# A change to a kernel

A Trainium2 kernel in raw Bass. Each change is traced through the code before it is run; then its result is given, and at the end why.

## The inputs

The reference program's inputs, by name, type and shape:

~~~text
x: float32 [2, 1024, 256]
ctx_1024: float32 [2, 77, 256]
L0_attn_Wq: float32 [256, 256]
L0_attn_bq: float32 [256]
L0_attn_Wk: float32 [256, 256]
L0_attn_bk: float32 [256]
L0_attn_Wv: float32 [256, 256]
L0_attn_bv: float32 [256]
L0_attn_q_scale: float32 [16]
L0_attn_q_bias: float32 [16]
L0_attn_k_scale: float32 [16]
L0_attn_k_bias: float32 [16]
L0_attn_v_scale: float32 [16]
L0_attn_v_bias: float32 [16]
L0_attn_Wo: float32 [256, 256]
L0_attn_bo: float32 [256]
L0_xattn_Wq: float32 [256, 256]
L0_xattn_bq: float32 [256]
L0_xattn_Wk: float32 [256, 256]
L0_xattn_bk: float32 [256]
L0_xattn_Wv: float32 [256, 256]
L0_xattn_bv: float32 [256]
L0_xattn_Wo: float32 [256, 256]
L0_xattn_bo: float32 [256]
L0_ffn_router_w: float32 [8, 256]
L0_ffn_router_b: float32 [8]
L0_ffn_expert_w: float32 [8, 256, 256]
L0_ffn_expert_b: float32 [8, 256]
L1_attn_qkv_w: float32 [256, 768]
L1_attn_qkv_b: float32 [768]
L1_attn_out_w: float32 [256, 256]
L1_attn_out_b: float32 [256]
L1_xattn_Wq: float32 [256, 256]
L1_xattn_bq: float32 [256]
L1_xattn_Wk: float32 [256, 256]
L1_xattn_bk: float32 [256]
L1_xattn_Wv: float32 [256, 256]
L1_xattn_bv: float32 [256]
L1_xattn_gamma: float32 [256]
L1_xattn_beta: float32 [256]
L1_ffn_Wr: float32 [256, 8]
L1_ffn_br: float32 [8]
L1_ffn_W1: float32 [8, 256, 1024]
L1_ffn_b1: float32 [8, 1024]
L1_ffn_W2: float32 [8, 1024, 256]
L1_ffn_b2: float32 [8, 256]
~~~

## The kernel

This version passes the check below. Parts that the changes do not touch are left out, as marked.

~~~python
from contextlib import ExitStack
import concourse.bass as bass
from concourse import mybir
F32 = mybir.dt.float32
BF16 = mybir.dt.bfloat16
I32 = mybir.dt.int32
U32 = mybir.dt.uint32
ALU = mybir.AluOpType
ACT = mybir.ActivationFunctionType
AX = mybir.AxisListType
P = 128
B, S, D = 2, 1024, 256
KD = D // P
NH, HD = 16, 16
T = B * S // P
TB = T // B
C = 77
E, F = 8, 1024
KF = F // P
BANK = 512
G = 4
NG = NH // G
NU = B * NG
SLOT = 32
# ... lines 25 to 32 left out
SCALE = HD ** -0.5
TOPK = 32
LOWEST = -3.0e38
# ... lines 36 to 42 left out
    def f32(self, n):
        a = self.at
        self.at += n
        assert self.at <= self.size, (self.at, self.size)
        return self.arena[:, a:a + n]
    def bf16(self, n):
        return self.f32((n + 1) // 2).bitcast(BF16)
def fills(causal):
    out = []
    for i in range(TB):
        keys = (i + 1) * P if causal else S
        for k in range(0, keys, BANK):
            out.append((i, k // BANK, min(BANK, keys - k)))
    return out
def build(nc, a, out):
# ... lines 58 to 64 stand in the diff
            return sems[name]
        SIZE = 53200
        arena = ctx.enter_context(nc.sbuf_tensor("arena", [P, SIZE], F32))
        PS = ctx.enter_context(nc.psum_tensor("banks", [P, 8, BANK], F32))
        R = Region(arena, SIZE)
        def scratch(name, shape, dt=F32):
            return nc.dram_tensor(name, shape, dt, kind="Internal").ap()
        parts_dram = [scratch(f"parts{l}", [2, NPART, B * D, S], BF16) for l in range(2)]
        v_dram = [scratch(f"v{l}", [NU, P, TB, G * SLOT]) for l in range(2)]
        o_dram = [scratch(f"o{l}", [B * D, S]) for l in range(2)]
# ... lines 75 to 80 left out
        hT = R.f32(KD * B * S).rearrange("p (k n) -> p k n", k=KD)
        ident = R.f32(P)
# ... lines 83 to 90 left out
        std = R.f32(T)
        rstd = R.f32(T)
# ... lines 93 to 99 stand in the diff
        b_out = [R.f32(D) for _ in range(2)]
        b_qk1 = R.f32(4)
        ln_scale = R.f32(3 * HD).rearrange("p (s d) -> p s d", s=3)
        ln_bias = R.f32(3 * HD).rearrange("p (s d) -> p s d", s=3)
        cmean = R.f32(9 * NH)
        xb_out = R.f32(D)
        gamma, beta = R.f32(D), R.f32(D)
        xq_b = [R.f32(KD) for _ in range(2)]
# ... lines 108 to 120 stand in the diff
                        ("L0_xattn_Wq", 0), ("L1_xattn_Wq", 1), ("L0_xattn_Wo", 0)]
# ... lines 122 to 128 stand in the diff
            ZW = 2048
            zero_tile = R.f32(ZW)
            tmp = R.f32(P)
            @block.sync
            def _(sp):
                def load(dst, src, name):
                    sp.dma_start(dst, src).then_inc(sem(name), 16)
                for b in range(B):
                    for t in range(0, TB, 4):
                        load(x[:, b * TB + t:b * TB + t + 4, :],
# ... lines 139 to 166 left out
                for l in range(2):
                    rows = xs_dram[l].rearrange("(p r) d -> p (r d)", p=P)
                    for n0 in range(0, NS * D, ZW):
                        w = min(ZW, NS * D - n0)
                        sp.dma_start(rows[:, n0:n0 + w], zero_tile[:, 0:w]).then_inc(sem("xs_clear"), 16)
            @block.gpsimd
            def _(pool):
                pool.memset(zero_tile, 0.0).then_inc(sem("zeroed"), 1)
                pool.memset(tmp, 0.0).then_inc(sem("const"), 1)
# ... lines 176 to 185 stand in the diff
                          allow_small_or_imprecise_dtypes=True).then_inc(sem("const"), 1)
                pool.wait_ge(sem("const"), 10)
                pool.affine_select(out=ident, in_=tmp, compare_op=ALU.not_equal, fill=1.0, base=0,
                                   pattern=[[-1, P]], channel_multiplier=1).then_inc(sem("const"), 1)
                pool.affine_select(out=hmask, in_=hmask, compare_op=ALU.is_ge, fill=0.0, base=0,
                                   pattern=[[-HD, 8]], channel_multiplier=1).then_inc(sem("const"), 1)
                pool.affine_select(out=upper, in_=onesb, compare_op=ALU.is_gt, fill=0.0, base=0,
                                   pattern=[[1, P]], channel_multiplier=-1).then_inc(sem("const"), 1)
                pool.affine_select(out=future, in_=tmp, compare_op=ALU.is_ge, fill=MASKED, base=0,
# ... lines 195 to 206 stand in the diff
            @block.vector
            def _(dve):
                dve.wait_ge(sem("w0_in"), W0_IN)
                flat = w_qkv[0].rearrange("p k (h d) -> p (k h) d", d=HD)
                dve.tensor_reduce(cmean, flat, AX.X, ALU.add).then_inc(sem("centre"), 1)
                dve.wait_ge(sem("centre"), 1)
                dve.tensor_scalar(cmean, cmean, 1.0 / HD, None, ALU.mult).then_inc(sem("centre"), 1)
                dve.wait_ge(sem("centre"), 2)
                dve.tensor_tensor(flat, flat, cmean.unsqueeze(2).to_broadcast([P, 9 * NH, HD]),
                                  ALU.subtract).then_inc(sem("centre"), 1)
            @block.tensor
            def _(pe):
                pe.wait_ge(sem("const"), CONST)
                pe.wait_ge(sem("xw_in"), XW_IN)
                for n in range(len(xw_names)):
                    if n >= 2:
                        pe.wait_ge(sem("xwT"), n - 1)
# ... lines 224 to 234 left out
                pe.wait_ge(sem("xwT"), len(xw_names))
# ... lines 236 to 256 left out
            def _(dve):
                dve.wait_ge(sem("const"), CONST)
                for n in range(len(xw_names)):
                    dve.wait_ge(sem("xwT_ps"), n + 1)
                    src = PS[:, n % 2, 0:KD * D].rearrange("p (k n) -> p k n", k=KD)
                    if n < 4:
                        dve.tensor_copy(xw_t[n], src).then_inc(sem("xwT"), 1)
# ... lines 264 to 270 stand in the diff
                for l in range(2):
                    for half in range(KD):
                        dve.wait_ge(sem("kt_ps"), n + 1)
                        if n:
                            dve.wait_ge(sem("kblk"), n * B)
                        dve.tensor_scalar(kt_raw[:, 0, :], PS[:, 3 + n % 2, 0:B * C], xk_b[l][:, half:half + 1], None,
                                          ALU.add).then_inc(sem("kt"), 1)
# ... lines 278 to 280 left out
                                              hmask.unsqueeze(2).to_broadcast([P, 8, C]), ALU.mult).then_inc(sem("kblk"), 1)
                        n += 1
                n = 0
                for l in range(2):
                    for b in range(B):
                        dve.wait_ge(sem("vx_ps"), n + 1)
                        if n:
                            dve.wait_ge(sem("xv"), n)
                        dst = xv[l][0:C, b, :, 0:HD]
                        dve.tensor_tensor(vx_raw[0:C], PS[0:C, 5 + n % 2, 0:D], xv_b[l][0:C], ALU.add).then_inc(sem("vx"), 1)
                        dve.wait_ge(sem("vx"), n + 1)
                        if l == 1:
                            dve.tensor_tensor(vx_mask[0:C], vx_raw[0:C], vx_raw[0:C], ALU.is_equal).then_inc(sem("vxm"), 1)
                            dve.wait_ge(sem("vxm"), b + 1)
                            dve.copy_predicated(dst, vx_mask[0:C].rearrange("p (h d) -> p h d", h=NH),
                                                vx_raw[0:C].rearrange("p (h d) -> p h d", h=NH)).then_inc(sem("xv"), 1)
                        else:
# ... lines 298 to 313 stand in the diff
                dve.wait_ge(sem(x_sem), x_val)
                for t in range(T):
# ... lines 316 to 320 left out
                dve.tensor_scalar(std, mv[:, :, 1], LN_EPS, None, ALU.add).then_inc(sem(s + "_var"), 1)
# ... lines 322 to 326 left out
                                      ALU.mult).then_inc(sem(s + "_h"), 1)
            @block.scalar
            def _(act):
                act.wait_ge(sem(s + "_var"), 1)
                act.activation(std, std, ACT.Sqrt).then_inc(sem(s + "_std"), 1)
                for t in range(T):
                    act.wait_ge(sem(s + "_tr"), t + 1)
                    act.copy(hT[:, :, t * P:(t + 1) * P],
                             PS[:, 6 + t % 2, 0:KD * P].rearrange("p (k n) -> p k n", k=KD)).then_inc(sem(s + "_hT"), 1)
            @block.tensor
            def _(pe):
                pe.wait_ge(sem("const"), CONST)
                for t in range(T):
                    pe.wait_ge(sem(s + "_h"), t + 1)
                    if t >= 2:
                        pe.wait_ge(sem(s + "_hT"), t - 1)
                    for k in range(KD):
                        mm = pe.transpose(PS[:, 6 + t % 2, k * P:(k + 1) * P], h[:, t, k * P:(k + 1) * P], ident)
                    mm.then_inc(sem(s + "_tr"), 1)
        def add_bias(block, s, bias, wsem, wval):
            @block.gpsimd
            def _(pool):
                pool.wait_ge(sem(s + "_h"), T)
                pool.wait_ge(sem(wsem), wval)
                pool.tensor_tensor(x, x, bias.unsqueeze(1).to_broadcast([P, T, D]), ALU.add).then_inc(sem(s + "_xb"), 1)
        def split_chunks(s, R_parts, u_bufs, source, dest):
            def act_part(act, i):
                if i < 16:
                    ps, bias, ready, val = source(i)
                    act.wait_ge(sem(ready), val)
                    if i >= 3:
# ... lines 358 to 364 stand in the diff
                    act.activation(dest(i - 1, 1), src, ACT.Identity).then_inc(sem(s + "_s2"), 1)
            def pool_part(pool, i):
                if i < 16:
                    pool.wait_ge(sem(s + "_s1"), i + 1)
                    pool.tensor_tensor(u_bufs[i % 3], u_bufs[i % 3], dest(i, 0), ALU.subtract).then_inc(sem(s + "_r1"), 1)
                if i >= 1 and i - 1 < 16:
                    pool.wait_ge(sem(s + "_s2"), i)
                    pool.wait_ge(sem(s + "_r1"), i)
                    pool.tensor_tensor(dest(i - 1, 2), u_bufs[(i - 1) % 3], dest(i - 1, 1), ALU.subtract).then_inc(sem(s + "_s3"), 1)
# ... lines 374 to 376 left out
            sp.wait_ge(sem(s + "_s1"), 8 * (b + 1))
# ... lines 378 to 383 left out
        def qkv0(block):
# ... lines 385 to 395 left out
            def dest(i, n):
                return parts[i // TB][:, n, :, (i % TB) * P:(i % TB + 1) * P]
# ... lines 398 to 414 left out
                        pe.wait_ge(sem(s + "_n"), t + 1)
                        if t >= 2:
                            pe.wait_ge(sem(s + "_s1"), t - 1)
# ... lines 418 to 442 left out
                        dve.reciprocal(ss[t % 4], ss[t % 4]).then_inc(sem(s + "_rs"), 1)
            @block.scalar
            def _(act):
                for i in range(T):
                    act.wait_ge(sem(s + "_var"), i + 1)
                    act.activation(ss[i % 4], ss[i % 4], ACT.Sqrt).then_inc(sem(s + "_std"), 1)
                    if i >= 4:
                        act_split(act, i - 4)
                for i in range(T - 4, T + 1):
                    act_split(act, i)
# ... lines 453 to 459 left out
                    pool.wait_ge(sem(s + "_rs"), t + 1)
# ... lines 461 to 466 left out
                                       ALU.add).then_inc(sem(s + "_n"), 1)
# ... lines 468 to 484 left out
            def _(sp):
                for t in range(T):
                    sp.wait_ge(sem(s + "_v"), t + 1)
                    b = t // TB
                    sp.dma_start(v_dram[0][b * NG:(b + 1) * NG, :, t % TB, :].rearrange("g p n -> p g n"),
                                 vt[t % 2].rearrange("p (g j) s -> p g (j s)", g=NG)).then_inc(sem(f"{s}_vst{t % 2}"), 16)
                    if t == TB + 5:
                        store_parts(sp, s, 0, 0, parts)
                store_parts(sp, s, 0, 1, parts)
        def qkv1(block):
# ... lines 495 to 499 left out
            def where(i):
                b, m, half = i // 8, (i % 8) // 2, i % 2
                return b, m, half
            def source(i):
                b, m, half = where(i)
                return PS[:, 4 + i % 2, :], b_qk1[:, m:m + 1], s + "_ps", i + 1
            def dest(i, n):
                b, m, half = where(i)
                return parts[b][:, n, m, half * BANK:(half + 1) * BANK]
# ... lines 509 to 511 left out
                pe.wait_ge(sem("w_in"), W_IN)
# ... lines 513 to 516 left out
                        pe.wait_ge(sem(s + "_s1"), i - 1)
# ... lines 518 to 529 left out
            def _(act):
                act.wait_ge(sem("w_in"), W_IN)
                for i in range(17):
                    act_split(act, i)
            @block.gpsimd
            def _(pool):
                pool.wait_ge(sem("e0_x"), T)
                for v in vt:
                    pool.memset(v[:, :, HD:SLOT], 1.0).then_inc(sem(s + "_vpad"), 1)
                for i in range(17):
                    pool_split(pool, i)
            @block.vector
            def _(dve):
                dve.wait_ge(sem("w_in"), W_IN)
# ... lines 544 to 553 left out
            def _(sp):
                for t in range(T):
                    sp.wait_ge(sem(s + "_v"), t + 1)
                    b = t // TB
                    sp.dma_start(v_dram[1][b * NG:(b + 1) * NG, :, t % TB, :].rearrange("g p n -> p g n"),
                                 vt[t % 2].rearrange("p (g j) s -> p g (j s)", g=NG)).then_inc(sem(f"{s}_vst{t % 2}"), 16)
                for b in range(B):
                    store_parts(sp, s, 1, b, parts)
        def attention(block, l, causal):
# ... lines 563 to 659 left out
            def pv(pe, u, r, kt):
# ... lines 661 to 664 left out
                for bank in range(2):
                    c0, c1 = max(lo, bank * BANK), (bank + 1) * BANK
# ... lines 667 to 675 left out
                pe.wait_ge(sem("const"), CONST)
# ... lines 677 to 706 left out
            def _(act):
                def unit(u):
                    for st in range(STEPS):
# ... lines 710 to 716 left out
                        act.activation(prob[st % PR][:, lo:S], score[st % 2][:, lo:S], ACT.Exp,
                                       scale=SCALE).then_inc(sem(s + "_exp"), 1)
# ... lines 719 to 722 left out
            def _(dve):
# ... lines 724 to 731 left out
                def maxima(u):
                    for f in range(NF):
                        j, i, kb, w = unit_fills[f]
# ... lines 735 to 761 left out
        def project(block, l):
            s, at, lns = f"p{l}", f"a{l}", ("ln0", "ln3")[l]
# ... lines 764 to 772 left out
                sp.dma_start(OT, o_dram[l].rearrange("(c p) t -> p c t", p=P)).then_inc(sem(s + "_ot"), 16)
# ... lines 774 to 785 left out
                dve.wait_ge(sem(s + "_ot"), 16)
# ... lines 787 to 791 left out
                    dve.wait_ge(sem(s + "_y"), t + 1)
                    dve.tensor_tensor(x[:, t, :], x[:, t, :], PS[:, t % 2, 0:D], ALU.add).then_inc(sem(s + "_x"), 1)
            @block.tensor
            def _(pe):
                for t in range(T):
# ... lines 797 to 800 left out
                    if t == 0:
                        pe.wait_ge(sem("w_in"), W_IN)
                    for k in range(KD):
                        mm = pe.matmul(PS[:, t % 2, 0:D], OT[:, b * KD + k, (t % TB) * P:(t % TB + 1) * P],
                                       w_out[l][:, k, :], start=(k == 0), stop=(k == KD - 1))
                    mm.then_inc(sem(s + "_y"), 1)
# ... lines 807 to 1002 stand in the diff
                                     z_dram[b].rearrange("h t p d -> (h t p d)").rearrange("(t p d) -> p t d", t=TB, p=P)
                                     ).then_inc(sem(f"{s}_z{b}"), 16)
                @block.vector
                def _(dve):
                    for b in range(B):
                        dve.wait_ge(sem(f"{s}_z{b}"), 16)
                        for t in range(b * TB, (b + 1) * TB):
                            dve.tensor_tensor(h[:, t, :], h[:, t, :], z[:, t, :], ALU.add).then_inc(sem(s + "_hz"), 1)
# ... lines 1011 to 1028 left out
                def _(act):
                    act.wait_ge(sem(s + "_var2"), 1)
                    act.activation(std, std, ACT.Sqrt).then_inc(sem(s + "_std2"), 1)
                @block.gpsimd
                def _(pool):
                    for t in range(T):
                        pool.wait_ge(sem(s + "_n2"), t + 1)
                        pool.tensor_tensor(h[:, t, :], h[:, t, :], gamma, ALU.mult).then_inc(sem(s + "_g2"), 1)
                        pool.wait_ge(sem(s + "_g2"), t + 1)
                        pool.tensor_tensor(h[:, t, :], h[:, t, :], beta, ALU.add).then_inc(sem(s + "_gb"), 1)
        def moe(block, l, free_sem, free_val):
            s, lns = f"e{l}", ("ln2", "ln5")[l]
# ... lines 1041 to 1140 left out
                def _(act):
                    for e in range(E):
                        act.wait_ge(sem(s + "_wep"), e + 1)
                        act.copy(WeT[:, e * KD * D:(e + 1) * KD * D], PS[:, 4 + e % 2, :]).then_inc(sem(s + "_weT"), 1)
            @block.scalar
            def _(act):
                act.wait_ge(sem(s + "_ld"), 1)
                act.activation(tb, ta, ACT.Exp).then_inc(sem(s + "_le"), 1)
# ... lines 1149 to 1221 left out
            def _(pool):
                pool.wait_ge(sem(s + "_pos"), 1)
                pool.wait_ge(sem("xs_clear"), 16 * 2 * -(-NS * D // 2048))
                pool.wait_ge(sem(lns + "_h"), T)
                for t in range(T):
                    pool.indirect_dma_start(
                        out=xs_dram[l], out_offset=bass.IndirectOffsetOnAxis(ap=posi[:, t:t + 1], axis=0),
# ... lines 1229 to 1231 left out
                for t in range(T):
                    if t >= NY:
                        pool.wait_ge(sem(s + "_x"), t - NY + 1)
# ... lines 1235 to 1243 stand in the diff
                with eng.Fori(1, NS // 2) as i:
                    body(eng, i * 2, 0, 2, i)
                    body(eng, i * 2 + 1, 1, 3, i)
                body(eng, NS - 1, 0, 2, NS // 2)
# ... lines 1248 to 1267 left out
            def _(pe):
# ... lines 1269 to 1274 left out
                def body(pe, st, r, used, n):
# ... lines 1276 to 1284 left out
                    if not big:
                        if used > 1:
                            pe.wait_ge(sem(s + "_yb"), st - 1)
                        ps = PS[:, 2 + r, 0:D]
                        for k in range(KD):
                            pe.matmul(ps, xsT[r][:, k, :], WeT[:, bass.ds(e * (KD * D) + k * D, D)], start=(k == 0), stop=False)
                        pe.matmul(ps, onesb[0:NPART, :], b1[:, bass.ds(e * D, D)], start=False, stop=True).then_inc(sem(s + "_y"), 1)
# ... lines 1292 to 1294 left out
                    for half in range(2):
                        ps = PS[:, 2 + half, :]
# ... lines 1297 to 1310 left out
                    ps = PS[:, 6, 0:D]
                    for k in range(KF):
                        pe.matmul(ps, h1T[0][:, k, :], W2[:, bass.ds(e * (KF * D) + k * D, D)], start=(k == 0), stop=False)
                    pe.matmul(ps, onesb[0:NPART, :], b2[:, bass.ds(e * D, D)], start=False, stop=True).then_inc(sem(s + "_y"), 1)
                tiles(pe, body)
            @block.scalar
            def _(act):
                def body(act, st, r, used, n):
# ... lines 1319 to 1323 left out
                    act.wait_ge(sem(s + "_y"), st + 1)
# ... lines 1325 to 1329 left out
            def _(dve):
                if big:
                    def body(dve, st, r, used, n):
                        dve.wait_ge(sem(s + "_h1tp"), st + 1)
                        dve.tensor_copy(h1T[0].rearrange("p (a k) n -> p a (k n)", a=2), PS[:, 4:6, :]).then_inc(sem(s + "_h1T"), 1)
                    tiles(dve, body)
                for t in range(T):
                    dve.wait_ge(sem(f"{s}_yg{t % NY}"), 16 * (t // NY + 1))
                    dve.scalar_tensor_tensor(out=x[:, t, :], in0=yg[t % NY], scalar=gate[:, t:t + 1], in1=x[:, t, :],
                                             op0=ALU.mult, op1=ALU.add).then_inc(sem(s + "_x"), 1)
# ... lines 1340 to 1364 left out
            def _(sp):
                for t in range(T):
                    sp.wait_ge(sem("e1_x"), t + 1)
                    sp.dma_start(out[t // TB, (t % TB) * P:(t % TB + 1) * P, :], x[:, t, :]).then_inc(sem("out"), 16)
                sp.wait_ge(sem("out"), 16 * T)
# ... lines 1370 to 1384 left out
~~~

## The check

Each version is built for the chip and then run in the instruction-level simulator with its race detector on. The run must end, and the outputs must be finite and agree with the reference within bounds. A version can fail by a data race, a semaphore race, a deadlock, NaN or inf, wrong values, a read of memory that it has not written, or a refusal by the build. The simulator fills memory that was never written with NaN and refuses most reads of bytes that still belong to an earlier tile.

## Change 1, to the kernel above

~~~diff
--- before.py
+++ after.py
@@ -58,7 +58,7 @@
     ctx = ExitStack()
     with ctx:
         sems = {}
-        KEPT = ("const", "w_in", "xw_in", "kblk", "xv", "xwo", "xs_clear", "x_in", "out", "e0_x")
+        KEPT = ("const", "w_in", "xw_in", "kblk", "xv", "xs_clear", "x_in", "out", "e0_x")
         def sem(name):
             if name not in sems:
                 sems[name] = nc.alloc_semaphore(name)
@@ -93,7 +93,6 @@
         count = R.f32(32)
         order = R.f32(E)
         hmask = R.f32(8)
-        pick = R.f32(NG * D).rearrange("p (g n) -> p g n", g=NG)
         base_mark = R.at
         w_qkv = [R.f32(3 * 3 * D).rearrange("p (k n) -> p k n", k=3) for _ in range(2)]
         w_out = [R.f32(KD * D).rearrange("p (k n) -> p k n", k=KD) for _ in range(2)]
@@ -108,13 +107,13 @@
         xk_b = [R.f32(KD) for _ in range(2)]
         xv_b = [R.f32(D) for _ in range(2)]
         xwqT = [R.f32(KD * D).rearrange("p (k n) -> p k n", k=KD) for _ in range(2)]
-        xwo = R.f32(NG * D).rearrange("p (g n) -> p g n", g=NG)
+        xwo = R.f32(KD * D).rearrange("p (k n) -> p k n", k=KD)
         ctxT = R.f32(KD * B * C).rearrange("p (k n) -> p k n", k=KD)
         kblk = [R.f32(B * KD * 8 * C).rearrange("p (b k j c) -> p b k j c", b=B, k=KD, j=8) for _ in range(2)]
         xv = [R.f32(B * NH * SLOT).rearrange("p (b h s) -> p b h s", b=B, h=NH) for _ in range(2)]
         work_mark = R.at
         W0_IN, XW_IN, W_IN = 16 * 12, 16 * (8 + 2 * 5), 16 * 13
-        CONST = 33
+        CONST = 17
         def prepare(block):
             R.at = work_mark
             xw_names = [("L0_xattn_Wk", 0), ("L0_xattn_Wv", 0), ("L1_xattn_Wk", 1), ("L1_xattn_Wv", 1),
@@ -122,7 +121,6 @@
             xw_raw = [R.f32(KD * D).rearrange("p (k n) -> p k n", k=KD) for _ in xw_names]
             xw_t = [R.f32(KD * D).rearrange("p (k n) -> p k n", k=KD) for _ in range(4)]
             ctx_raw = R.f32(B * D).rearrange("p (b d) -> p b d", b=B)
-            ctx_wo = R.f32(KD * D).rearrange("p (k n) -> p k n", k=KD)
             kt_raw = R.f32(KD * B * C).rearrange("p (k n) -> p k n", k=KD)
             vx_raw = R.f32(D)
             vx_mask = R.f32(D).bitcast(I32)
@@ -176,10 +174,9 @@
                 pool.memset(onesf, 1.0).then_inc(sem("const"), 1)
                 pool.memset(onesb, 1.0).then_inc(sem("const"), 1)
                 pool.memset(hmask, 1.0).then_inc(sem("const"), 1)
-                pool.memset(pick.rearrange("p g n -> p (g n)"), 0.0).then_inc(sem("const"), 1)
-                pool.memset(xwo.rearrange("p g n -> p (g n)"), 0.0).then_inc(sem("const"), 1)
                 for l in range(2):
-                    pool.memset(xv[l].rearrange("p b h s -> p (b h s)"), 0.0).then_inc(sem("const"), 1)
+                    pool.memset(xv[l][:, :, :, 0:HD], 0.0).then_inc(sem("const"), 1)
+                    pool.memset(xv[l][:, :, :, HD:SLOT], 1.0).then_inc(sem("const"), 1)
                 pool.iota(count, pattern=[[1, 32]], base=0, channel_multiplier=0,
                           allow_small_or_imprecise_dtypes=True).then_inc(sem("const"), 1)
                 pool.iota(order, pattern=[[-1, E]], base=E, channel_multiplier=0,
@@ -195,12 +192,7 @@
                                    pattern=[[-1, P]], channel_multiplier=1).then_inc(sem("const"), 1)
                 pool.affine_select(out=futureT, in_=tmp, compare_op=ALU.is_ge, fill=MASKED, base=0,
                                    pattern=[[1, P]], channel_multiplier=-1).then_inc(sem("const"), 1)
-                for j in range(G):
-                    for g in range(NG):
-                        blk = pick[:, g, (g * G + j) * HD:(g * G + j + 1) * HD]
-                        pool.affine_select(out=blk, in_=blk, compare_op=ALU.not_equal, fill=1.0, base=-SLOT * j,
-                                           pattern=[[-1, HD]], channel_multiplier=1).then_inc(sem("const"), 1)
-                pool.wait_ge(sem("const"), 15 + 16)
+                pool.wait_ge(sem("const"), 15)
                 pool.affine_select(out=hmask, in_=hmask, compare_op=ALU.is_ge, fill=0.0, base=HD - 1,
                                    pattern=[[HD, 8]], channel_multiplier=-1).then_inc(sem("const"), 1)
                 pool.tensor_copy(identb, ident).then_inc(sem("const"), 1)
@@ -264,7 +256,7 @@
                     elif n < 6:
                         dve.tensor_copy(xwqT[n - 4], src).then_inc(sem("xwT"), 1)
                     else:
-                        dve.tensor_copy(ctx_wo, src).then_inc(sem("xwT"), 1)
+                        dve.tensor_copy(xwo, src).then_inc(sem("xwT"), 1)
                 dve.wait_ge(sem("ctxT_ps"), 1)
                 dve.tensor_copy(ctxT, PS[:, 2, 0:KD * B * C].rearrange("p (k n) -> p k n", k=KD)).then_inc(sem("ctxT"), 1)
                 n = 0
@@ -298,16 +290,6 @@
                             dve.tensor_copy(dst, vx_raw[0:C].rearrange("p (h d) -> p h d", h=NH)).then_inc(sem("xv"), 1)
                         n += 1
                 dve.wait_ge(sem("xv"), 2 * B)
-            wo_rows = scratch("wo_rows", [D, D])
-            @block.sync
-            def _(sp):
-                sp.wait_ge(sem("xwT"), len(xw_names))
-                sp.dma_start(wo_rows.rearrange("(k p) n -> p k n", p=P), ctx_wo).then_inc(sem("wo_st"), 16)
-                sp.wait_ge(sem("wo_st"), 16)
-                sp.wait_ge(sem("const"), CONST)
-                for j in range(G):
-                    src = wo_rows.rearrange("(g j d) n -> j d g n", g=NG, j=G)
-                    sp.dma_start(xwo[SLOT * j:SLOT * j + HD], src[j]).then_inc(sem("xwo"), 16)
         def ln(block, s, x_sem, x_val, transposed=True):
             @block.vector
             def _(dve):
@@ -358,7 +340,7 @@
                         act.wait_ge(sem(s + "_s3"), i - 2)
                     kw = {} if bias is None else {"bias": bias}
                     act.activation(u_bufs[i % 3], ps, ACT.Identity, **kw).then_inc(sem(s + "_u"), 1)
-                    act.activation(dest(i, 0), ps if not isinstance(ps, tuple) else ps[0], ACT.Identity, **kw).then_inc(sem(s + "_s1"), 1)
+                    act.activation(dest(i, 0), ps, ACT.Identity, **kw).then_inc(sem(s + "_s1"), 1)
                 if i >= 1 and i - 1 < 16:
                     act.wait_ge(sem(s + "_r1"), i)
                     src = u_bufs[(i - 1) % 3]
@@ -807,196 +789,257 @@
         def cross(block, l, top):
             s, lns = f"x{l}", ("ln1", "ln4")[l]
             R.at = work_mark
-            HC = 4 * C
-            cell = R.f32(1)
+            cell = R.f32(2 * 10).rearrange("p (r n) -> p r n", r=2)
             qt = [R.f32(KD * P).rearrange("p (k n) -> p k n", k=KD) for _ in range(2)]
             sc = [R.f32(NH * C).rearrange("p (h c) -> p h c", h=NH) for _ in range(2)]
-            left = [R.f32(NH * C).rearrange("p (h c) -> p h c", h=NH) for _ in range(2)]
             ex = [R.f32(NH * C).rearrange("p (h c) -> p h c", h=NH) for _ in range(2)]
+            left = [R.f32(NH * C).rearrange("p (h c) -> p h c", h=NH) for _ in range(2)] if top else None
             m8 = [R.f32(NH * 8 * 4).rearrange("p (r h e) -> p r h e", r=4, h=NH) for _ in range(2)]
             rs = [R.f32(NH) for _ in range(2)]
             wT = [R.f32(NH * P).rearrange("p (h n) -> p h n", h=NH) for _ in range(2)]
             ot = [R.f32(NG * P).rearrange("p (g n) -> p g n", g=NG) for _ in range(2)]
-            wo = xwo if l == 0 else pick
+            cx = [R.f32(D) for _ in range(2)]
+            ct = [R.f32(KD * P).rearrange("p (k n) -> p k n", k=KD) for _ in range(2)]
             if l == 1:
                 z_dram = scratch("z", [B, NH, TB, P, HD])
-                zb = [R.f32(D) for _ in range(2)]
                 z = R.f32(T * D).rearrange("p (t d) -> p t d", t=T)
-            WITH = 1 if top else 0
+            GROUPS = ((0, 6, 0, 0), (6, 2, 1, 0), (8, 4, 1, 2 * C), (12, 4, 2, 0))
+            OUTS = ((0, 0, 2, 6 * C), (12 * C, 2, 1, 4 * C))
+            QB, WB, OB, TB7 = 3, 4, 6, 7
+            NLAG = 2 if top else 3
+            def late(v):
+                return not isinstance(v, int) or v > 0
+            def inside(t):
+                return not isinstance(t, int) or 0 <= t < T
             def each(body):
-                def run(eng, b):
-                    if b == 0:
-                        body(eng, 0, 0, 0, 0, 0)
-                        body(eng, 0, 1, 1, 1, 0)
-                        with eng.Fori(1, TB // 2) as i:
-                            body(eng, 0, i * 2, 0, 2, i)
-                            body(eng, 0, i * 2 + 1, 1, 3, i)
-                    else:
-                        with eng.Fori(TB // 2, TB) as i:
-                            body(eng, 1, i * 2, 0, 2, i)
-                            body(eng, 1, i * 2 + 1, 1, 3, i)
+                def run(eng):
+                    for t in range(-1, 4):
+                        body(eng, t, t % 2)
+                    with eng.Fori(2, 7) as i:
+                        body(eng, i * 2, 0)
+                        body(eng, i * 2 + 1, 1)
+                    for t in range(14, T + 3):
+                        body(eng, t, t % 2)
                 return run
-            def cols(t):
-                return slice(t * P, (t + 1) * P) if isinstance(t, int) else bass.ds(t * P, P)
-            def pe_front(pe, b, t, r, used):
-                if used:
-                    pe.wait_ge(sem(s + "_y"), t)
-                    if used > 0:
-                        pe.wait_ge(sem(s + "_xd"), t)
-                for half in range(KD):
-                    for k in range(KD):
-                        mm = pe.matmul(PS[:, 6, half * P:(half + 1) * P], xwqT[l][:, k, half * P:(half + 1) * P],
-                                       hT[:, k, cols(t)], start=(k == 0), stop=(k == KD - 1))
-                mm.then_inc(sem(s + "_q"), 1)
-                pe.wait_ge(sem(s + "_qt"), t * KD + KD)
-                if used:
-                    pe.wait_ge(sem(s + "_scout"), t)
-                for c in range(4):
-                    kb = kblk[l][:, b, c // 2, (c % 2) * 4:(c % 2) * 4 + 4, :]
-                    mm = pe.matmul(PS[:, c, 0:HC], qt[r][:, c // 2, :], kb.rearrange("p j c -> p (j c)"),
-                                   start=True, stop=True)
-                mm.then_inc(sem(s + "_s"), 1)
-            def pe_back(pe, b, t, r, used):
-                pe.wait_ge(sem(s + "_w"), t + 1)
-                for c in range(4):
-                    if used or c >= 2:
-                        pe.wait_ge(sem(s + "_wt"), t * 4 + c - 1)
-                    for j in range(4):
-                        mm = pe.transpose(PS[0:C, 4 + c % 2, j * P:(j + 1) * P], ex[r][:, c * 4 + j, :], ident)
-                    mm.then_inc(sem(s + "_wtp"), 1)
-                pe.wait_ge(sem(s + "_wt"), t * 4 + 4)
-                if used:
-                    pe.wait_ge(sem(s + "_ot"), t)
-                for g in range(NG):
-                    for j in range(G):
-                        mm = pe.matmul(PS[SLOT * j:SLOT * (j + 1), 7, g * P:(g + 1) * P], xv[l][0:C, b, g * G + j, :],
-                                       wT[r][0:C, g * G + j, :], start=True, stop=True)
-                mm.then_inc(sem(s + "_op"), 1)
-                pe.wait_ge(sem(s + "_ot"), t + 1)
-                for g in range(NG):
-                    mm = pe.matmul(PS[:, 6, 0:D], ot[r][:, g, :], wo[:, g, :], start=(g == 0), stop=(g == NG - 1))
-                mm.then_inc(sem(s + "_y"), 1)
             @block.tensor
             def _(pe):
                 pe.wait_ge(sem(lns + "_hT"), T)
                 pe.wait_ge(sem("kblk"), 4 * B)
                 pe.wait_ge(sem("xv"), 2 * B)
-                pe.wait_ge(sem("xwo"), 16 * G)
-                def body(eng, b, t, r, used, n):
-                    pe_front(eng, b, t, r, used)
-                    pe_back(eng, b, t, r, used)
-                run = each(body)
-                for b in range(B):
-                    run(pe, b)
+                def query(t, r):
+                    if late(t - 3) and l == 0:
+                        pe.wait_ge(sem(s + "_xd"), t - 3)
+                    if late(t):
+                        pe.wait_ge(sem(s + "_qt"), t * KD)
+                    for half in range(KD):
+                        for k in range(KD):
+                            mm = pe.matmul(PS[:, QB, half * P:(half + 1) * P], xwqT[l][:, k, half * P:(half + 1) * P],
+                                           hT[:, k, t * P:(t + 1) * P], start=(k == 0), stop=(k == KD - 1))
+                    mm.then_inc(sem(s + "_q"), 1)
+                def scores(t, r, b):
+                    pe.wait_ge(sem(s + "_qt"), t * KD + KD)
+                    if late(t):
+                        pe.wait_ge(sem(s + "_scout"), t * 2)
+                    for h0, hn, bank, col in GROUPS:
+                        kb = kblk[l][:, b, h0 // 8, h0 % 8:h0 % 8 + hn, :]
+                        mm = pe.matmul(PS[:, bank, col:col + hn * C], qt[r][:, h0 // 8, :],
+                                       kb.rearrange("p j c -> p (j c)"), start=True, stop=True)
+                    mm.then_inc(sem(s + "_s"), 1)
+                def turn_weights(t, r, c):
+                    if c == 0:
+                        pe.wait_ge(sem(s + "_w"), t + 1)
+                    if late(t * 4 + c - 1):
+                        pe.wait_ge(sem(s + "_wt"), t * 4 + c - 1)
+                    for j in range(4):
+                        mm = pe.transpose(PS[0:C, WB + c % 2, j * P:(j + 1) * P], ex[r][:, c * 4 + j, :], ident)
+                    mm.then_inc(sem(s + "_wtp"), 1)
+                def context(t, r, b):
+                    pe.wait_ge(sem(s + "_wt"), t * 4 + 4)
+                    if late(t):
+                        pe.wait_ge(sem(s + "_ot"), t)
+                    for g in range(NG):
+                        for j in range(G):
+                            mm = pe.matmul(PS[SLOT * j:SLOT * (j + 1), OB, g * P:(g + 1) * P], xv[l][0:C, b, g * G + j, :],
+                                           wT[r][0:C, g * G + j, :], start=True, stop=True)
+                    mm.then_inc(sem(s + "_op"), 1)
+                def turn_context(t, r):
+                    pe.wait_ge(sem(s + "_ot"), t + 1)
+                    if late(t):
+                        pe.wait_ge(sem(s + "_n"), t)
+                    for g in range(NG):
+                        mm = pe.transpose(PS[:, TB7, g * P:(g + 1) * P], ot[r][:, g, :], ident)
+                    mm.then_inc(sem(s + "_otp"), 1)
+                def output(t, r):
+                    pe.wait_ge(sem(s + "_n"), t + 1)
+                    if late(min(t + 5, T) * KD):
+                        pe.wait_ge(sem(s + "_qt"), min(t + 5, T) * KD)
+                    for k in range(KD):
+                        mm = pe.transpose(PS[:, QB, k * P:(k + 1) * P], cx[r][:, k * P:(k + 1) * P], ident)
+                    mm.then_inc(sem(s + "_ctp"), 1)
+                    pe.wait_ge(sem(s + "_ct"), t + 1)
+                    for k in range(KD):
+                        mm = pe.matmul(PS[:, QB, D:2 * D], ct[r][:, k, :], xwo[:, k, :], start=(k == 0), stop=(k == KD - 1))
+                    mm.then_inc(sem(s + "_y"), 1)
+                for t in range(-1, T + 3):
+                    r, o = t % 2, (t + 1) % 2
+                    if inside(t + 1):
+                        query(t + 1, o)
+                    if inside(t - 1):
+                        turn_weights(t - 1, o, 0)
+                        turn_weights(t - 1, o, 1)
+                    if inside(t + 1):
+                        scores(t + 1, o, (t + 1) // TB)
+                    if inside(t - 1):
+                        turn_weights(t - 1, o, 2)
+                        turn_weights(t - 1, o, 3)
+                        context(t - 1, o, (t - 1) // TB)
+                    if inside(t - 2):
+                        turn_context(t - 2, r)
+                    if inside(t - 3) and l == 0:
+                        output(t - 3, o)
             @block.scalar
             def _(act):
-                def body(act, b, t, r, used, n):
+                def queries(t, r):
                     act.wait_ge(sem(s + "_q"), t + 1)
                     for half in range(KD):
-                        act.activation(qt[r][:, half, :], PS[:, 6, half * P:(half + 1) * P], ACT.Identity,
+                        act.activation(qt[r][:, half, :], PS[:, QB, half * P:(half + 1) * P], ACT.Identity,
                                        bias=xq_b[l][:, half:half + 1]).then_inc(sem(s + "_qt"), 1)
-                    if top:
-                        act.wait_ge(sem(s + "_s"), t + 1)
-                        if used > 1:
-                            act.wait_ge(sem(s + "_d"), t - 1)
-                            act.wait_ge(sem(s + "_topped"), (t - 1) * NH)
-                        act.copy(sc[r].rearrange("p (c j) k -> p c (j k)", c=4), PS[:, 0:4, 0:HC]).then_inc(sem(s + "_scout"), 1)
-                    act.wait_ge(sem(s + "_d"), t + 1)
-                    act.activation(ex[r], ex[r], ACT.Exp, scale=SCALE if top else 1.0).then_inc(sem(s + "_e"), 1)
-                    for c in range(4):
-                        act.wait_ge(sem(s + "_wtp"), t * 4 + c + 1)
-                        act.copy(wT[r][0:C, c * 4:c * 4 + 4, :], PS[0:C, 4 + c % 2, :].rearrange("p (j n) -> p j n", j=4)
-                                 ).then_inc(sem(s + "_wt"), 1)
-                run = each(body)
-                for b in range(B):
-                    run(act, b)
+                def copy_weights(t, r, c):
+                    act.wait_ge(sem(s + "_wtp"), t * 4 + c + 1)
+                    if late(t - 1):
+                        act.wait_ge(sem(s + "_op"), t - 1)
+                    act.copy(wT[r][0:C, c * 4:c * 4 + 4, :], PS[0:C, WB + c % 2, :].rearrange("p (j n) -> p j n", j=4)
+                             ).then_inc(sem(s + "_wt"), 1)
+                def body(act, t, r):
+                    o = 1 - r
+                    if top and inside(t - 1):
+                        act.wait_ge(sem(s + "_d2"), t)
+                        act.activation(left[o], left[o], ACT.Exp, scale=SCALE).then_inc(sem(s + "_e2"), 1)
+                    if inside(t + 1):
+                        queries(t + 1, o)
+                    if inside(t - 1):
+                        copy_weights(t - 1, o, 0)
+                        copy_weights(t - 1, o, 1)
+                    if top and inside(t + 1):
+                        act.wait_ge(sem(s + "_s"), t + 2)
+                        if late(t):
+                            act.wait_ge(sem(s + "_d"), t)
+                            act.wait_ge(sem(s + "_k0"), t * NH)
+                        for c0, bank, nb, w in OUTS:
+                            act.copy(sc[o].rearrange("p h c -> p (h c)")[:, c0:c0 + nb * w].rearrange("p (a n) -> p a n", a=nb),
+                                     PS[:, bank:bank + nb, 0:w]).then_inc(sem(s + "_scout"), 1)
+                    if inside(t - 1):
+                        copy_weights(t - 1, o, 2)
+                        copy_weights(t - 1, o, 3)
+                    if inside(t):
+                        act.wait_ge(sem(s + "_d"), t + 1)
+                        act.activation(ex[r], ex[r], ACT.Exp, scale=SCALE if top else 1.0).then_inc(sem(s + "_e"), 1)
+                    if inside(t - 1):
+                        act.wait_ge(sem(s + "_op"), t)
+                        if late(t - 2):
+                            act.wait_ge(sem(s + "_otp"), t - 2)
+                        act.copy(ot[o], PS[:, OB, :].rearrange("p (g n) -> p g n", g=NG)).then_inc(sem(s + "_ot"), 1)
+                    if l == 0 and inside(t - 3):
+                        act.wait_ge(sem(s + "_ctp"), t - 2)
+                        if late(t - 4):
+                            act.wait_ge(sem(s + "_y"), t - 4)
+                        act.copy(ct[o], PS[:, QB, 0:D].rearrange("p (k n) -> p k n", k=KD)).then_inc(sem(s + "_ct"), 1)
+                each(body)(act)
             @block.gpsimd
             def _(pool):
-                def body(pool, b, t, r, used, n):
-                    pool.wait_ge(sem(s + "_m"), (t + 1) * (NH if top else 1))
-                    if top:
-                        pool.wait_ge(sem(s + "_scout"), t + 1)
-                    if used > 1:
-                        pool.wait_ge(sem(s + "_wtp"), (t - 1) * 4)
-                    src = m8[r][:, 0, :, 0:1]
-                    pool.tensor_tensor(ex[r], sc[r], src.to_broadcast([P, NH, C]), ALU.subtract).then_inc(sem(s + "_d"), 1)
-                    if top:
-                        pool.wait_ge(sem(s + "_rs"), t + 1)
-                        pool.tensor_tensor(ex[r], ex[r], rs[r].unsqueeze(2).to_broadcast([P, NH, C]), ALU.mult).then_inc(sem(s + "_w"), 1)
-                run = each(body)
-                for b in range(B):
-                    run(pool, b)
+                def less_max(dst, src, r):
+                    return pool.tensor_tensor(dst, src, m8[r][:, 0, :, 0:1].to_broadcast([P, NH, C]), ALU.subtract)
+                def body(pool, t, r):
+                    o = 1 - r
+                    if top and inside(t - 1):
+                        pool.wait_ge(sem(s + "_topped"), t * NH)
+                        less_max(left[o], left[o], o).then_inc(sem(s + "_d2"), 1)
+                        pool.wait_ge(sem(s + "_e2"), t)
+                        pool.wait_ge(sem(s + "_e"), t)
+                        pool.tensor_tensor(ex[o], ex[o], left[o], ALU.subtract).then_inc(sem(s + "_w"), 1)
+                    if inside(t):
+                        pool.wait_ge(sem(s + "_m"), (t + 1) * (NH if top else 1))
+                        if late(t - 1):
+                            pool.wait_ge(sem(s + "_wtp"), (t - 1) * 4)
+                        less_max(ex[r], sc[r], r).then_inc(sem(s + "_d"), 1)
+                each(body)(pool)
             @block.vector
             def _(dve):
                 if l == 0:
                     dve.wait_ge(sem("ln1_xb"), 1)
-                def back(dve, t, r, used, n):
-                    dve.wait_ge(sem(s + "_op"), t + 1)
-                    dve.tensor_copy(ot[r], PS[:, 7, :].rearrange("p (g n) -> p g n", g=NG)).then_inc(sem(s + "_ot"), 1)
-                    dve.wait_ge(sem(s + "_y"), t + 1)
-                    if l == 0:
-                        row = x[:, t, :] if isinstance(t, int) else x[:, bass.ds(t, 1), :].rearrange("p a d -> p (a d)")
-                        dve.tensor_tensor(row, row, PS[:, 6, 0:D], ALU.add).then_inc(sem(s + "_xd"), 1)
-                    else:
-                        if used > 1:
-                            dve.wait_ge(sem(f"{s}_zst{r}"), 16 * n)
-                        dve.tensor_copy(zb[r], PS[:, 6, 0:D]).then_inc(sem(s + "_xd"), 1)
-                def body(dve, b, t, r, used, n):
+                else:
+                    dve.wait_ge(sem(lns + "_h"), T)
+                def largest(t, r):
                     hn = t * NH
-                    if top:
-                        dve.wait_ge(sem(s + "_scout"), t + 1)
-                        if used > 1:
-                            dve.wait_ge(sem(s + "_d"), t - 1)
-                        dve.memset(cell, 0.0)
-                        for k in range(4):
-                            if k:
-                                dve.wait_ge(sem(f"{s}_k{k - 1}"), hn + NH)
-                                dve.memset(cell, 0.0)
-                            for hd in range(NH):
-                                src = (sc if k == 0 else left)[r][:, hd, :]
-                                dve.max(m8[r][:, k, hd, :], src).then_inc(sem(s + "_m" if k == 0 else f"{s}_m{k}"), 1)
-                            dve.wait_ge(sem(s + "_m" if k == 0 else f"{s}_m{k}"), hn + NH)
-                            dve.memset(cell, 0.0)
-                            for hd in range(NH):
-                                src = (sc if k == 0 else left)[r][:, hd, :]
-                                dve.match_replace(out=left[r][:, hd, :], in_to_replace=m8[r][:, k, hd, :], in_values=src,
-                                                  imm_value=LOWEST).then_inc(sem(f"{s}_k{k}" if k < 3 else s + "_topped"), 1)
-                        dve.wait_ge(sem(s + "_topped"), hn + NH)
-                        dve.wait_ge(sem(s + "_e"), t + 1)
-                        dve.scalar_tensor_tensor(out=ex[r], in0=left[r], scalar=LOWEST, in1=ex[r], op0=ALU.is_equal,
-                                                 op1=ALU.mult).then_inc(sem(s + "_sel"), 1)
-                        dve.wait_ge(sem(s + "_sel"), t + 1)
-                    else:
-                        dve.wait_ge(sem(s + "_s"), t + 1)
-                        if used > 1:
-                            dve.wait_ge(sem(s + "_d"), t - 1)
-                        dve.tensor_scalar(sc[r].rearrange("p (c j) k -> p c (j k)", c=4), PS[:, 0:4, 0:HC], -3.4028234e38, None,
-                                          ALU.max).then_inc(sem(s + "_scout"), 1)
-                        dve.wait_ge(sem(s + "_scout"), t + 1)
-                        dve.tensor_reduce(m8[r][:, 0, :, 0], sc[r], AX.X, ALU.max).then_inc(sem(s + "_m"), 1)
-                        dve.wait_ge(sem(s + "_e"), t + 1)
-                    dve.tensor_reduce(rs[r], ex[r], AX.X, ALU.add).then_inc(sem(s + "_sum"), 1)
+                    dve.wait_ge(sem(s + "_scout"), t * 2 + 2)
+                    dve.memset(cell[:, r, 8:9], 0.0)
+                    if late(t - 1):
+                        dve.wait_ge(sem(s + "_w"), t - 1)
+                        dve.memset(cell[:, r, 9:10], 0.0)
+                    for k in range(4):
+                        if k:
+                            dve.wait_ge(sem(f"{s}_k{k - 1}"), hn + NH)
+                            dve.memset(cell[:, r, 2 * k:2 * k + 1], 0.0)
+                        for hd in range(NH):
+                            src = (sc if k == 0 else left)[r][:, hd, :]
+                            dve.max(m8[r][:, k, hd, :], src).then_inc(sem(s + "_m" if k == 0 else f"{s}_m{k}"), 1)
+                        dve.wait_ge(sem(s + "_m" if k == 0 else f"{s}_m{k}"), hn + NH)
+                        dve.memset(cell[:, r, 2 * k + 1:2 * k + 2], 0.0)
+                        for hd in range(NH):
+                            src = (sc if k == 0 else left)[r][:, hd, :]
+                            dve.match_replace(out=left[r][:, hd, :], in_to_replace=m8[r][:, k, hd, :], in_values=src,
+                                              imm_value=LOWEST).then_inc(sem(f"{s}_k{k}" if k < 3 else s + "_topped"), 1)
+                def maxima(t, r):
+                    dve.wait_ge(sem(s + "_s"), t + 1)
+                    if late(t - 1):
+                        dve.wait_ge(sem(s + "_d"), t - 1)
+                    for c0, bank, nb, w in OUTS:
+                        dve.tensor_scalar(sc[r].rearrange("p h c -> p (h c)")[:, c0:c0 + nb * w].rearrange("p (a n) -> p a n", a=nb),
+                                          PS[:, bank:bank + nb, 0:w], -3.4028234e38, None, ALU.max).then_inc(sem(s + "_scout"), 1)
+                    dve.wait_ge(sem(s + "_scout"), t * 2 + 2)
+                    dve.tensor_reduce(m8[r][:, 0, :, 0], sc[r], AX.X, ALU.max).then_inc(sem(s + "_m"), 1)
+                def normalize(t, r):
+                    o = PS[:, TB7, :].rearrange("p (h s) -> p h s", h=NH)
+                    dve.wait_ge(sem(s + "_otp"), t + 1)
+                    dve.tensor_scalar(rs[r], o[:, :, HD], 1e-30, None, ALU.max).then_inc(sem(s + "_sum"), 1)
                     dve.wait_ge(sem(s + "_sum"), t + 1)
                     dve.reciprocal(rs[r], rs[r]).then_inc(sem(s + "_rs"), 1)
-                    if not top:
-                        dve.wait_ge(sem(s + "_rs"), t + 1)
-                        dve.tensor_tensor(ex[r], ex[r], rs[r].unsqueeze(2).to_broadcast([P, NH, C]), ALU.mult).then_inc(sem(s + "_nrm"), 1)
-                        dve.wait_ge(sem(s + "_nrm"), t + 1)
+                    dve.wait_ge(sem(s + "_rs"), t + 1)
+                    if late(t - 1):
+                        if l == 0:
+                            dve.wait_ge(sem(s + "_ctp"), t - 1)
+                        else:
+                            dve.wait_ge(sem(f"{s}_zst{r}"), (t - r) * 8)
+                    dve.tensor_tensor(cx[r].rearrange("p (h d) -> p h d", h=NH), o[:, :, 0:HD],
+                                      rs[r].unsqueeze(2).to_broadcast([P, NH, HD]), ALU.mult).then_inc(sem(s + "_n"), 1)
+                def body(dve, t, r):
+                    o = 1 - r
+                    if inside(t):
+                        if top:
+                            largest(t, r)
+                        else:
+                            maxima(t, r)
+                    if inside(t - NLAG):
+                        normalize(t - NLAG, r if NLAG == 2 else o)
+                    if not top and inside(t):
+                        dve.wait_ge(sem(s + "_e"), t + 1)
                         dve.tensor_scalar(ex[r], ex[r], 0.0, None, ALU.max).then_inc(sem(s + "_w"), 1)
-                    back(dve, t, r, used, t // 2 if isinstance(t, int) else n)
-                run = each(body)
-                for b in range(B):
-                    run(dve, b)
+                    if l == 0 and inside(t - 3):
+                        dve.wait_ge(sem(s + "_y"), t - 2)
+                        row = x[:, t - 3, :] if isinstance(t, int) else x[:, bass.ds(t - 3, 1), :].rearrange("p a d -> p (a d)")
+                        dve.tensor_tensor(row, row, PS[:, QB, D:2 * D], ALU.add).then_inc(sem(s + "_xd"), 1)
+                each(body)(dve)
             if l == 1:
                 @block.sync
                 def _(sp):
-                    def body(sp, b, t, r, used, n):
-                        sp.wait_ge(sem(s + "_xd"), t + 1)
+                    def store(t, r):
+                        sp.wait_ge(sem(s + "_n"), t + 1)
                         sp.dma_start(z_dram[b].rearrange("h t p d -> t p h d")[t - b * TB],
-                                     zb[r].rearrange("p (h d) -> p h d", h=NH)).then_inc(sem(f"{s}_zst{r}"), 16)
-                    run = each(body)
+                                     cx[r].rearrange("p (h d) -> p h d", h=NH)).then_inc(sem(f"{s}_zst{r}"), 16)
                     for b in range(B):
-                        run(sp, b)
+                        with sp.Fori(b * TB // 2, (b + 1) * TB // 2) as i:
+                            store(i * 2, 0)
+                            store(i * 2 + 1, 1)
                         for r in range(2):
                             sp.wait_ge(sem(f"{s}_zst{r}"), 16 * (b + 1) * TB // 2)
                         sp.dma_start(z[:, b * TB:(b + 1) * TB, :],
@@ -1235,9 +1278,6 @@
                     pool.indirect_dma_start(
                         out=yg[t % NY], out_offset=None, in_=ys_dram[l],
                         in_offset=bass.IndirectOffsetOnAxis(ap=posi[:, t:t + 1], axis=0)).then_inc(sem(f"{s}_yg{t % NY}"), 16)
-            @block.vector
-            def _(dve):
-                pass
             def tiles(eng, body):
                 body(eng, 0, 0, 0, 0)
                 body(eng, 1, 1, 1, 0)
~~~

### Trace

1. The hunks, in order.
- KEPT: the name "xwo" leaves the list.
- Constants: `pick` (NG*D words) goes and `xwo` shrinks to KD*D. `CONST` goes from 33 to 17.
- prepare: `ctx_wo` goes, the memsets of `pick` and `xwo` go, and `xv` gets two memsets per layer (0.0 below HD, 1.0 in HD:SLOT). The 16 `affine_select` on `pick` go, and a wait becomes 15. DVE copies into `xwo`. The sync block through `wo_rows` goes.
- split_chunks: the tuple test on `ps` goes.
- cross: rewritten as a software pipeline over `t` from -1 to T+2. Banks are 0-2 scores, 3 queries/outputs (QB), 4-5 weight transposes, 6 context, 7 turned context. PE is fully unrolled; the other engines use `Fori(2, 7)` for the middle trips.
- moe: an empty vector block goes.

2. Does the const count still add up? Before the first wait come tmp, onesf, onesb, hmask, two `xv` memsets for each of 2 layers, and two iotas: 4 + 4 + 2 = 10, matching `pool.wait_ge(sem("const"), 10)`. Five selects follow (ident, hmask, upper, future, futureT), giving 15, the new wait. The final hmask select and the identb copy give 17 = `CONST`. The old count was 10 + 5 + 16 + 2 = 33, so the two agree.

3. Who writes `xwo` before cross reads it, now that the "xwo" wait is gone? `dve.tensor_copy(xwo, src).then_inc(sem("xwT"), 1)` does, for n = 6. PE runs `pe.wait_ge(sem("xwT"), len(xw_names))` in prepare, so PE passes that value before any later matmul. This closes.

4. Do `xv`'s ones race with the copy of values? DVE writes only `xv[l][0:C, b, :, 0:HD]`, and starts after `dve.wait_ge(sem("const"), CONST)`. The memsets come before 17, so they are ordered.

5. Space: the base loses 1024 + 512 words. In cross, `cell` adds 19, `cx` 512 and `ct` 512, while `left` may drop and layer 1's `zb` (512) goes. The total falls for either layer.

6. Score layout: GROUPS put heads 0-5 in bank 0 (6*77 = 462), 6-7 in bank 1 at 0-153, 8-11 in bank 1 at 154-461, and 12-15 in bank 2 (308). OUTS read banks 0 and 1 at width 462, then bank 2 at 308. Each piece fits 512 fp32, and head order is kept. Two matmuls with `start=True` share bank 1 on disjoint columns. As the Trainium skill's PSUM page states, a first matmul clears written bits over the bank but not data, and neither group accumulates further. The layout is sound.

7. Are the values sensible? Context uses `xv[l][0:C, b, g*G+j, :]`, with columns 16-31 being ones, so a head's column HD after the transpose is the sum of its weights. `normalize` reads `o[:, :, HD]` with heads at 32 columns each: 16*32 = 512 = bank 7. In the top case `ex - left` leaves only replaced entries, because LOWEST less the maximum goes through Exp to 0 for those entries. The arithmetic holds.

8. Now bank 3 for layer 0. Its users on PE are `query` (columns 0-255) and `output` (transposes in 0-255, result in 256-511). Readers are ACT (`queries`, `ct` copy) and DVE (`x` add). The question is which waits order `query` against the DVE reads. In `query(t, r)` the lines are `if late(t - 3) and l == 0:` and `pe.wait_ge(sem(s + "_xd"), t - 3)`.

9. Who raises `_xd`? Only DVE: `if l == 0 and inside(t - 3):`, `dve.wait_ge(sem(s + "_y"), t - 2)`, then the add with `.then_inc(sem(s + "_xd"), 1)`. At DVE trip 3 the wait is y >= 1, for tile 0.

10. Who raises `_y`? Only the end of `output` on PE, called as `if inside(t - 3) and l == 0: output(t - 3, o)`, the last thing in a PE trip. So `output(0)` sits in PE trip 3.

11. PE by hand, layer 0, T = 16:
- trip -1: query(0), scores(0). late(-3) is false.
- trip 0: query(1); late(-2) false.
- trip 1: query(2); late(-1) false. Weights and context of tile 0.
- trip 2: query(3); late(0) false. turn_context(0).
- trip 3: begins with `query(4, 0)`. late(4 - 3) = late(1) is true, so PE waits for `_xd` >= 1.

At that point `output(0)` has not been issued, because it comes at the end of this same trip. `_y` is 0, DVE stands at y >= 1 in trip 3 at the latest, and `_xd` is 0.

12. Is there any way out of that wait? Could `_xd` start above zero? The name is "x0_xd" and is raised nowhere else in the printed code. Could PE take `output(0)` early? The Trainium skill's TensorE page says only LDWEIGHTS may be pulled ahead, with matmuls in program order, and a wait at the head of the stream holds everything later on PE. `output` itself reinforces the order: output(0) waits `_qt` >= min(0+5, 16)*2 = 10, which needs the queries of tiles 0 to 4. So output(0) needs query(4), query(4) needs `_xd` 1, and `_xd` 1 needs output(0). The cycle is closed. The general form is the same: query(t+1) asks for tile t-3 to be added, while that tile's output comes later in the same trip.

13. Does the pipeline reach trip 3? In ACT, scores(0) to weights(0) need `_s`, `_d`, `_e` and `_w` of tile 0; each depends on trips 0 to 2 of the other engines. For the ot copy of tile 0, ACT in trip 1 waits op >= 1, which PE issues in trip 1. No earlier cycle shows. Either way PE cannot pass trip 3.

14. Other places, briefly. Context waits `_ot` >= t, turn_context waits `_n` >= t, `turn_weights` waits `_wt` >= t*4 + c - 1, and scores wait `_scout` >= 2t, so banks 0-2 and 4-7 are handed over in order. For layer 1 the `_xd` wait is skipped, and `cx` reuse waits `_zst{r}` at (t-r)*8, e.g. 16 for t = 2 or 3.

15. Weighing: no build rule or earlier race turned up. The cycle at query(4) in layer 0's cross attention does not depend on schedule, and it stops PE before any output of that phase. The forecast is a deadlock.

Verdict before the run: it deadlocks (chance of passing: 3 in 100).

### Result

The version deadlocked.

~~~text
DeadlockException: Deadlock detected!
simulate(): machine quiescent with 11 timeline(s) still parked — deadlock:
  Core 0: PE waits for DVE, DVE waits for PE.
  The program has branches, so an instruction said to be still to come may never run.
  Core 0: PE is stuck at I-5191 (EventSemaphore, just before kernel.py:836): x0_xd (Sem196) is 0 and must be >= 1. DVE I-7041 (TensorTensor, kernel.py:1030) would add 1, but comes 3 instructions after I-7035, where DVE is stuck; 7 more instructions would add to it.
  Core 0: DVE is stuck at I-7035 (TensorScalarPtr, kernel.py:1004): x0_otp (Sem195) is 1 and must be >= 2. PE I-5246 (Matmult, kernel.py:870) would add 1, but comes 48 instructions after I-5191, where PE is stuck; 14 more instructions would add to it.
  Core 0: PL is stuck at I-6395 (EventSemaphore, just before kernel.py:959): x0_e2 (Sem204) is 3 and must be >= 4. ACT I-6179 (Activation, kernel.py:917) would add 1, but comes 20 instructions after I-6145, where ACT is stuck; 4 more instructions would add to it.
  Core 0: SP is 
~~~

## Trying a fix

Steps 8 to 12 found this: PE at I-5191 needs `x0_xd` >= 1 for `query(4)`, ahead of `output(0)`. DVE stops earlier in trip 3, at `x0_otp` >= 2. `query(t)` may ask only for t - 4. Without queries after trip 14, `output` must itself wait for `_xd`.

~~~diff
--- before.py
+++ after.py
@@ -828,6 +828,6 @@
                 pe.wait_ge(sem("xv"), 2 * B)
                 def query(t, r):
-                    if late(t - 3) and l == 0:
-                        pe.wait_ge(sem(s + "_xd"), t - 3)
+                    if late(t - 4) and l == 0:
+                        pe.wait_ge(sem(s + "_xd"), t - 4)
                     if late(t):
                         pe.wait_ge(sem(s + "_qt"), t * KD)
@@ -872,4 +872,6 @@
                 def output(t, r):
                     pe.wait_ge(sem(s + "_n"), t + 1)
+                    if late(t):
+                        pe.wait_ge(sem(s + "_xd"), t)
                     if late(min(t + 5, T) * KD):
                         pe.wait_ge(sem(s + "_qt"), min(t + 5, T) * KD)
~~~

Before `query(t)` PE has issued t - 4 outputs, and before `output(t)` it has issued t, so both waits ask only for work already issued. DVE reaches each count one trip earlier. The second wait covers the tail, where `_n` >= 13 comes before the add of tile 11 and does not protect bank 3. No space is added. The main risk is a fault later in the phase, or in layer 1, that the deadlock hid. Chance of passing: 72 in 100.

The patched version passed the check.

The run confirms that both waits can be met and that layer 0 drains; the patched version was not run on a chip. The `query` hunk cures the cycle. By the code the `output` hunk is needed for the tail, but no run tested the patch without it. The pipeline and its banks stay; the patch gives up only the overlap of a DVE add with the next use of bank 3, which the bank does not allow.

## Why change 1 failed

A wait can never be met when the increment that it needs depends on an instruction after that wait on the same engine. The rule comes from the code and the message. Before the change `pe_front` also waited for `_xd`, but for tile t - 1, whose output `pe_back` had issued in the preceding trip. A chip would hang too: the Trainium skill's debugging page lists unsatisfiable semaphore waits as a cause of hangs.

The trace in hindsight. The forecast of a deadlock was right, and steps 11 and 12 decided it. The trace missed another link: `normalize(1)` waits on `turn_context(1)`, which comes later in PE trip 3, and this is where DVE actually stopped.

Step 1 is too broad in "the other engines use `Fori(2, 7)`": SP, in layer 1, loops with `sp.Fori(b * TB // 2, (b + 1) * TB // 2)`.

Step 13 is false in "each depends on trips 0 to 2": `_s` for tile 0 is raised in PE trip -1.

Step 14 skipped bank 3's tail. In the failing version `output(13)` has no wait for the add of tile 12: with `NLAG` 2, `_n` >= 14 comes before that add in DVE trip 15. That would likely race, though no run shows it, since the deadlock comes first. The `_xd` wait in `output` covers it in the patched version.

To carry over. When a loop is software-pipelined across engines, list each engine's calls within one trip in order, and check that a buffer-reuse wait at the head of a trip asks only for work that depends, through every engine, on no instruction that comes after the wait on its own engine. Work of another engine in its trip of the same number is allowed if it meets this. Then check the drain trips, where the call holding that wait no longer runs.
